# Scheduling of the running row-maximum updates in the attention score loop

A Trainium2 kernel in Tile, reviewed for correctness before it was run.

## The reference

~~~python
import numpy as np
import jax
import jax.numpy as jnp
def _softmax(x, axis=-1):
    return jax.nn.softmax(x, axis=axis)
def _gelu(x):
    return jax.nn.gelu(x, approximate=True)
def _silu(x):
    return jax.nn.silu(x)
def _sigmoid(x):
    return jax.nn.sigmoid(x)
def _layernorm(x, axis=-1, eps=1e-05):
    m = jnp.mean(x, axis=axis, keepdims=True)
    v = jnp.var(x, axis=axis, keepdims=True)
    return (x - m) / jnp.sqrt(v + eps)
def _scatter_add(tgt, idx, src, axis=0):
    return tgt.at[idx].add(src)
def _segment_sum(src, seg, n):
    return jax.ops.segment_sum(src, seg, n)
kernel_name = 'mk_prb_d1_jaxref_r2_013e1a'
def setup_inputs(seed: int=0):
    np.random.seed(seed)
    _w = jnp.asarray
    def _L0_attn_setup():
        import jax, jax.numpy as jnp
        import numpy as np
        H = 2048
        D = H // 4
        key = jax.random.key(seed)
        k1, k2, k3, k4, k5 = jax.random.split(key, 5)
        x = jax.random.normal(k1, (4, 2048, H), dtype=jnp.float32)
        s_in = 1.0 / np.sqrt(H)
        Wqkv = jax.random.normal(k2, (H, 3 * D), dtype=jnp.float32) * s_in
        bqkv = jax.random.normal(k3, (3 * D,), dtype=jnp.float32) * 0.01
        Wo = jax.random.normal(k4, (D, H), dtype=jnp.float32) * (1.0 / np.sqrt(D))
        bo = jax.random.normal(k5, (H,), dtype=jnp.float32) * 0.01
        return {'x': x, 'Wqkv': Wqkv, 'bqkv': bqkv, 'Wo': Wo, 'bo': bo}
    _L0_attn_in = _L0_attn_setup()
    def _L0_ffn_setup():
        import jax, jax.numpy as jnp
        import numpy as np
        IN_F = 2048
        OUT_F = 2048
        RANK = 8
        NUM_EXPERTS = 64
        TOP_K = 16
        ROUTER_DIM = 16
        ALPHA = 32
        SCALING = ALPHA / TOP_K
        BOTTLENECK = NUM_EXPERTS * RANK
        key = jax.random.key(seed)
        ks = jax.random.split(key, 5)
        x = jax.random.normal(ks[0], (4, 2048, IN_F), dtype=jnp.float32)
        bound_a = float(np.sqrt(6.0 / IN_F))
        A_w = jax.random.uniform(ks[1], (BOTTLENECK, IN_F), jnp.float32, -bound_a, bound_a)
        B_w = jax.random.normal(ks[2], (OUT_F, BOTTLENECK), dtype=jnp.float32) * 0.02
        Wq_w = jax.random.normal(ks[3], (ROUTER_DIM, IN_F), dtype=jnp.float32) * 0.02
        keys = jax.random.normal(ks[4], (NUM_EXPERTS, ROUTER_DIM), dtype=jnp.float32) * 0.01
        return {'x': x, 'A_w': A_w, 'B_w': B_w, 'Wq_w': Wq_w, 'keys': keys}
    _L0_ffn_in = _L0_ffn_setup()
    _d = {'L0_attn_x': _L0_attn_in['x'], 'L0_attn_Wqkv': _L0_attn_in['Wqkv'], 'L0_attn_bqkv': _L0_attn_in['bqkv'], 'L0_attn_Wo': _L0_attn_in['Wo'], 'L0_attn_bo': _L0_attn_in['bo'], 'L0_ffn_A_w': _L0_ffn_in['A_w'], 'L0_ffn_B_w': _L0_ffn_in['B_w'], 'L0_ffn_Wq_w': _L0_ffn_in['Wq_w'], 'L0_ffn_keys': _L0_ffn_in['keys']}
    _x0 = _d['L0_attn_x']
    _d['L0_attn_x'] = jax.random.normal(jax.random.fold_in(jax.random.key(seed), 1), (2, 2048, 2048), dtype=_x0.dtype)
    del _x0
    return _d
def reference(L0_attn_x, L0_attn_Wqkv, L0_attn_bqkv, L0_attn_Wo, L0_attn_bo, L0_ffn_A_w, L0_ffn_B_w, L0_ffn_Wq_w, L0_ffn_keys):
    def _L0_attn_ref(x, Wqkv, bqkv, Wo, bo):
        import jax, jax.numpy as jnp
        import numpy as np
        H = 2048
        D = H // 4
        B, S, C = x.shape
        d = C // 4
        qkv = jnp.einsum('bsc,cf->bsf', x, Wqkv) + bqkv
        qkv = qkv.reshape(B, S, 3, d)
        q, k, v = (qkv[:, :, 0], qkv[:, :, 1], qkv[:, :, 2])
        scale = 1.0 / jnp.sqrt(jnp.float32(d)).astype(x.dtype)
        attn = jnp.einsum('bqd,bkd->bqk', q, k) * scale
        attn = jax.nn.softmax(attn, axis=-1)
        out = jnp.einsum('bqk,bkd->bqd', attn, v)
        return jnp.einsum('bqd,dc->bqc', out, Wo) + bo
    def _L0_ffn_ref(x, A_w, B_w, Wq_w, keys):
        import jax, jax.numpy as jnp
        import numpy as np
        IN_F = 2048
        OUT_F = 2048
        RANK = 8
        NUM_EXPERTS = 64
        TOP_K = 16
        ROUTER_DIM = 16
        ALPHA = 32
        SCALING = ALPHA / TOP_K
        BOTTLENECK = NUM_EXPERTS * RANK
        q = jnp.einsum('bsd,rd->bsr', x, Wq_w)
        scores = jnp.einsum('bsr,er->bse', q, keys)
        top_vals, top_idx = jax.lax.top_k(scores, TOP_K)
        top_w = jax.nn.softmax(top_vals, axis=-1)
        gate = jnp.sum(jax.nn.one_hot(top_idx, NUM_EXPERTS, dtype=top_w.dtype) * top_w[..., None], axis=-2)
        z = jnp.einsum('bsd,nd->bsn', x, A_w)
        z = z.reshape(*z.shape[:-1], NUM_EXPERTS, RANK)
        z_gated = (z * gate[..., None]).reshape(*z.shape[:-2], BOTTLENECK)
        out = jnp.einsum('bsn,on->bso', z_gated, B_w) * SCALING
        return out
    x = L0_attn_x
    xn = _layernorm(x, axis=-1)
    x = x + _L0_attn_ref(xn, L0_attn_Wqkv, L0_attn_bqkv, L0_attn_Wo, L0_attn_bo) + _L0_ffn_ref(xn, L0_ffn_A_w, L0_ffn_B_w, L0_ffn_Wq_w, L0_ffn_keys)
    return x
_drawn_inputs = setup_inputs
def setup_inputs(seed=0):
    import zlib
    import numpy as np
    out = dict(_drawn_inputs(seed))
    spreads = {}
    factors = {'L0_attn_bqkv': 5.802, 'L0_attn_bo': 5.737}
    for name, (base, spread) in spreads.items():
        noise = np.random.default_rng([zlib.crc32(name.encode()), seed]).standard_normal(out[name].shape)
        drawn = base * np.exp(spread * noise) if base else spread * noise
        out[name] = jnp.asarray(drawn.astype(out[name].dtype))
    for name, factor in factors.items():
        out[name] = (out[name] * factor).astype(out[name].dtype)
    return out
~~~

## The kernel before

This version passed the check below.

Parts that the change does not touch are left out, as marked.

~~~python
from contextlib import ExitStack
import concourse.bass as bass
import concourse.tile as tile
from concourse import mybir
from concourse.masks import make_identity
from concourse._compat import with_exitstack
F32 = mybir.dt.float32
FR = mybir.dt.float32r
AF = mybir.ActivationFunctionType
ALU = mybir.AluOpType
AX = mybir.AxisListType
PSUM = bass.MemoryType.PSUM
DRAM = bass.MemoryType.DRAM
P = 128
C = 2048
NCH = C // P
D = 512
ND = D // P
NE = 64
RANK = 8
RD = 16
TOPK = 16
T = 512
NT = T // P
VH = (D + RD) // 2
EPS = 1e-5
SCALE = 1.0 / (512.0 ** 0.5)
LOW = -3.0e38
def raw(ap):
    return ap.bitcast(F32)
class Ring:
    def __init__(self, pool, *tags):
        self.pool, self.tags, self.n = pool, tags, 0
    def __call__(self, shape, dtype, name):
# ... lines 35 to 39 left out
        whole = self.pool.tile([shape[0], n], dtype, name=name, tag=t, bufs=1)
# ... lines 41 to 46 left out
PASSES = ((1, 0), (0, 1), (0, 0))
@with_exitstack
def attn_ffn_kernel(ctx: ExitStack, tc, x, xT, wq, wv, wob, bqk, bv, bo, keysT, out):
    nc = tc.nc
    NTOK = x.shape[0]
    SEQ = 2048
    NB = NTOK // T
    BPB = SEQ // T
    NK = SEQ // P
    HC = NCH // 2
    NFP = 6
    dram = ctx.enter_context(tc.tile_pool(name="scratch", bufs=1, space=DRAM))
    const = ctx.enter_context(tc.tile_pool(name="const", bufs=1))
    sb = ctx.enter_context(tc.tile_pool(name="sb", bufs=1))
    psum = ctx.enter_context(tc.tile_pool(name="psum", bufs=1, space=PSUM))
# ... lines 62 to 71 left out
    for tag, words in order:
        sb.tile([P, words], F32, name=f"slot{tag}", tag=tag, bufs=1)
    banks = list(range(7))
    def acc(n=None):
        if n is None:
            n = banks.pop(0)
            banks.append(n)
        return psum.tile([P, T], F32, name="acc", tag=f"acc{n}", bufs=1)
    def misc(shape=None):
        return psum.tile(shape or [P, T], F32, name="misc", tag="misc", bufs=1)
    ident = const.tile([P, P], F32, name="ident")
    make_identity(nc, ident)
    nhalf = const.tile([P, NT], F32, name="nhalf")
# ... lines 85 to 100 left out
    def scratch(name, n):
        return [dram.tile([P, 2, T], F32, name=f"{name}{j}") for j in range(n)]
    q_d, k_d = ([scratch(f"{c}_d{i}_", 2) for i in range(NB)] for c in "qk")
    qs_d = [scratch(f"qs_d{j}_", 4) for j in range(NB // 2)]
    kp_d = [
        [dram.tile([P, 2, n, 2, 2, P], F32, name=f"kp_d{kb}_{s}") for s, n in enumerate((2, 2, 2, 1))]
# ... lines 107 to 109 left out
    oz_d = [dram.tile([2, ND, P, T], F32, name=f"oz_d{i}") for i in range(NB)]
    sq_d = [[dram.tile([P, HC * P], F32, name=f"sq_d{k}_{fp}") for fp in range(NFP)] for k in range(4)]
    sv_d = [[dram.tile([P, HC // 2, VH], F32, name=f"sv_d{k}_{g}") for g in range(2)] for k in range(4)]
    tw_d = [[dram.tile([P, 2, 2, T], F32, name=f"tw_d{p}_{kk}") for kk in range(ND)] for p in range(2)]
# ... lines 114 to 116 left out
    def store(dst, src):
        pending.append((dst, src))
    def flush():
        for dst, src in pending:
# ... lines 121 to 135 left out
    bv_sb = const.tile([P, ND], F32, name="bv_sb")
    kblk = const.tile([P, NT, NE], F32, name="kblk")
    bqk_sb = const.tile([P, 2 * ND], F32, name="bqk_sb")
# ... lines 139 to 144 left out
    def rstd(dst, var, n):
        ve = const.tile([P, NT], F32, name="ve", bufs=2)
# ... lines 147 to 156 left out
    def stats_steps(i, r, cols, out):
# ... lines 158 to 166 left out
        def rows(k):
            t, c = divmod(k, per)
            if k == 0:
                v["mv"] = const.tile([P, NT, 2], F32, name="mv", bufs=2)
                for n in range(len(r.tags) - 2):
                    load(n)
            if c == 0:
                v["st"] = const.tile([P, 4, 6], F32, name="st6", bufs=2)
# ... lines 175 to 177 left out
        def chain():
            mr = v["mr"] = const.tile([P, 2, NT], F32, name="mr", bufs=2)
            nc.vector.tensor_copy(mr[:, 0, :], v["mv"][:, :, 0])
            rstd(mr[:, 1, :], v["mv"][:, :, 1], NT)
        def spread_out():
            pt = misc([2 * NT, P])
            nc.tensor.transpose(pt, v["mr"].rearrange("p a t -> p (a t)"), ident)
            ts = const.tile([2 * NT, P], F32, name="ts", bufs=1)
            nc.scalar.copy(ts, pt)
            sd = dram.tile([2 * NT, P], F32, name=f"sd{i}")
# ... lines 188 to 196 left out
    def norm(i, mb):
        xn = []
        for c in range(NCH):
# ... lines 200 to 205 left out
            split_lo(xh[:, 1, :], xc, xh[:, 0, :])
            xn.append(xh)
        return xn
    def weights(src, shape, eng=None, queue=None, ring=None):
# ... lines 210 to 234 left out
    def router_in():
        qr = const.tile([P, NT, 32], F32, name="qr", bufs=1)
# ... lines 237 to 260 left out
    def first_block():
        xs0 = [r_xs, r_xs, r_xs] + [big(j) for j in range(16, 21)]
        xn = [r_xh([P, 2, T], FR, "xh") for c in range(NCH)]
        rows, mv = {}, const.tile([P, NT, 2], F32, name="mv", bufs=2)
        rs = const.tile([P, NT], F32, name="rs")
        nm = const.tile([P, NT], F32, name="nm")
# ... lines 267 to 275 left out
        def normal(t):
            st = const.tile([P, 4, 6], F32, name="st6", bufs=2)
# ... lines 278 to 326 left out
        def pieces(n):
            with behind("row", "nm", "mul"):
                while len(wh) < n:
                    eng = nc.gpsimd if 2 <= len(wh) < 5 else None
                    wh.append(wv_piece(0, len(wh), eng, ring=r_w0))
        pieces(1)
        turn(0, 0, 2)
# ... lines 334 to 376 left out
    def choose(qT):
# ... lines 378 to 385 left out
        m8 = const.tile([P, NT, 2, 8], F32, name="m8")
# ... lines 387 to 396 left out
        sm = const.tile([P, NT], F32, name="sm")
# ... lines 398 to 404 left out
    def gates(i, wk):
# ... lines 406 to 412 left out
        gd = dram.tile([NE, RANK, T], F32, name=f"gd{i}")
# ... lines 414 to 441 left out
    def ftile(i, f, xn, gx, then=None):
# ... lines 443 to 446 left out
        for ch in range(2):
            w = r_wu([P, HC, P], F32, "wu")
            last["sp"] = nc.sync.dma_start(w.rearrange("p k f -> p (k f)"), wq[fh, ch, 2 * kind + n])
            whole.append(w)
            for c4 in range(2):
                ws = w[:, 4 * c4 : 4 * c4 + 4, :]
# ... lines 453 to 485 left out
    PHASES = ("P1", "P2", "P6", "P5", "P3", "P7", "P4")
    WHERE = {"P1": (0, 0), "P2": (0, 1), "P4": (1, 1), "P5": 0, "P6": 1, "P7": 2, "P3": 3}
    GROUPS = ((10, 11, 12, 13), (16, 17, 18, 19), (20, 21, 0, 1), (2, 3, 4, 5))
    T_SLOTS = (14, 15, 30, 31, 22, 23, 24, 36, 34, 35, 32, 33)
    PAIRS = range(1, NB // 2)
    NCP = HC // 2
    xg, tsp, gfs, stat_steps = {}, {}, {}, {}
    ITEMS = {
# ... lines 494 to 616 left out
    XU, YU, XV, YV = {}, {}, {}, {}
    def phase_out(j, ph, it, ps, qr, gx):
        i0, i1 = 2 * j, 2 * j + 1
        if it == "V":
            t_of = [(t, p[:, :VH]) for t, p in enumerate(ps)]
            X_, Y_ = XV, YV
# ... lines 623 to 646 left out
        for n, p in t_of:
            if ph == "P1":
                nc.scalar.copy(x_at(n), p)
            elif ph == "P2":
                result(i0, 0, n, p, x_at(n))
            elif ph == "P6":
                nc.vector.tensor_tensor(x_at(n), x_at(n), p, ALU.add)
            elif ph == "P5":
                nc.vector.tensor_tensor(y_at(n), x_at(n), p, ALU.add)
            elif ph == "P3":
                result(i1, 0, n, p, y_at(n))
            elif ph == "P7":
                result(i1, 1, n, p, y_at(n))
                nc.vector.tensor_tensor(x_at(n), x_at(n), p, ALU.add)
            else:
                result(i0, 1, n, p, x_at(n))
    def phase(j, ph, n):
# ... lines 664 to 669 left out
        for m, it in enumerate(ITEMS[ph]):
            with behind("sp"):
                for st in loads.pop(0) if loads else []:
                    st()
            ps = [acc() for t in range(NT)] if it == "V" else acc()
            for g in range(2 if it == "V" else 1):
                w = ready.pop(n)
                n += 1
                if it != "V":
# ... lines 679 to 714 left out
    QO = ("P1", "P7", "P2", "P6", "P4", "P5", "P3")
    NPAIR = NB // 2
    NKS = NK // 2
# ... lines 718 to 726 left out
    MADE = ("P1", "P2", "P4", "P5", "P7", "P6", "P3")
    def key_steps(kb, d):
# ... lines 729 to 736 left out
        def out(n=2):
            for k in range(min(n, len(outs))):
                nc.sync.dma_start(*outs.pop(0))
        def one(n):
            a00, a01, a10, a11 = (quad(a, h) for a in range(2) for h in range(2))
# ... lines 742 to 760 left out
            if not two:
                outs.append((dst[:, n % 2], raw(st)))
            elif n % 2:
                outs.append((dst, raw(v["st"])))
            elif n == 6:
                outs.append((dst[:, 0], raw(st)))
        return load, [lambda n=n: one(n) for n in range(7)] + [out]
    KEYS = {}
# ... lines 769 to 816 left out
        qop[j, QO[n]] = hi, lo
    def key_load(i):
        if 2 * i >= NPAIR * NKS * 7:
            return
        t = r_kt([P, 2, 2, 2, P], FR, "kt")
        for o in range(2):
            k, step = seq[2 * i + o]
            j, m = divmod(k, NKS)
            kb = j // 2 * BPB + m // 2
            n = MADE.index(step)
            last["sp"] = nc.sync.dma_start(raw(t[:, o]), kp_d[kb][n // 2][:, :, n % 2, m % 2])
            kop[2 * i + o] = t[:, o]
    xn, qr = first_block()
    tile_of = lambda fp, fh: ND * (fp // 2) + 2 * fh + fp % 2
    for i in range(2):
        if i:
            s2 = stats_steps(2, r_xs, 1024, mbs)
            qr = values(i, xn, s2)
        nxt, gx, held, vsum = None, {}, {}, None
        pairs = [(0, True), (1, False), (2, True), (3, False), (4, True), (5, False)]
        if i:
            pairs = [(1, True), (0, False), (3, True), (2, False), (5, True), (4, False)]
        order = [(fp, fh, summed) for fp, summed in pairs for fh in range(2)]
        todo = {}
        if i == 0:
            s1 = stats_steps(1, r_xs, 1024, mbs)
            todo = {3 + k: s1[2 * k : 2 * k + 2] for k in range(4)}
            todo |= {7: s1[8:9], 8: s1[9:]}
        else:
            s3, q = stats_steps(3, r_xs, 1024, mbs), x_steps(1, 0, 0)
            todo = {1 + k: s3[2 * k : 2 * k + 2] for k in range(4)}
            todo |= {0: s2[8:9], 5: s3[8:9] + q[1][:1], 6: s3[9:] + q[1][1:2], 7: q[1][2:]}
            todo[1] = s2[9:] + todo[1]
            todo[3] = q[0] + todo[3]
        for k, (fp, fh, summed) in enumerate(order):
            f = tile_of(fp, fh)
            with behind("pe"):
                if k == 1:
                    qT = router(qr)
                if k == 2:
                    wk = choose(qT)
                if k == 4:
                    gf = gates(i, wk)
            if f >= 2 * ND:
                gx[f - 2 * ND] = gate(gf, f - 2 * ND)
            with behind("sp", "pe", "store"):
                for st in todo.get(k, []):
                    st()
            if k == 3 * ND - 1 and i == 0:
                nxt = norm(1, mbs[1])
            if k == 8 and i:
                r_t = big(*T_SLOTS)
            if (i, k) in ((0, 6), (1, 2), (1, 6), (1, 10)):
                m = 0 if i == 0 else 1 + k // 4
                vsum = m, value_sums_in(m)
            held[fh] = ftile(i, f, xn, gx)
            if k >= 8 and i:
                split_steps(1, "P1", 0, 0)[k - 8]()
            if fh == 1 and summed:
                flat = lambda w: w.rearrange("p k f -> p (k f)")
                four_sums(*(flat(w) for w in held[0] + held[1]), lambda n: sq_d[n][fp])
            if fh == 1 and vsum:
                value_sums(*vsum)
                vsum = None
        xn = nxt
    r_ph = wide(0, 1, 2, 3, 4, 5)
    r_pw = wide(8, 9, 7)
    r_xr = half(6, 7, 8)
    r_xu = big(6, 7, 8)
    r_xv = wide(6)
    r_yv = mid(2, 3)
    r_vs = mid(0, 1)
    r_ev = big(27, 28, 29, 9)
    fetch(0)
    fetch(1)
    n = 0
    for b in range(4, NB):
        stat_steps[b] = stats_steps(b, r_xr, 512, mbs)
    for j in PAIRS:
        for ph in PHASES:
            if j == PAIRS[-1] and ph == "P4":
                sA, sB, sC, sD = GROUPS
                r_qt = big(*sC, *sD, *sA, *sB)
                r_kt = big(*T_SLOTS[:3], 25, 26)
                r_vs = r_ev
            n = phase(j, ph, n)
    flush()
    free = [f"B{j}" for j in (*T_SLOTS[3:], 27, 28, 29, 9, 6, 7, 8)] + ["G7", "G8", "G6"]
    r_M = half(0, 1)
    r_mt = half(2)
    r_mq = half(3)
    r_mbc = half(4, 5)
    r_L = half(6)
    r_rl = half(7)
    r_ot = half(8)
    r_oo = mid(0, 1, 2, 3)
    ot_ = {}
    r_ll = mid(3)
    r_tp = mid(0, 1, 2, 3)
    r_ph = wide(0, 1, 2)
    r_vt = wide(3, 4, 5, 9)
    ks = {"R": mid(0, 1, 2, 3), "st": wide(0, 1, 2), "n": 2}
    S, tag_of, mbc, pt_, M, L, av, rl_, vt_, lsum = {}, {}, {}, {}, {}, {}, {}, {}, {}, {}
    ones = mid(2)([P, P], F32, "ones")
    nc.vector.memset(ones, 1.0)
    onesr = const.tile([P, P], FR, name="onesr")
    nc.scalar.copy(onesr, ones)
    NQ = T // 32
    mr32 = const.tile([P, 32], F32, name="mr32")
    with behind("dve"):
        nc.vector.memset(mr32, 0.0)
    mrT = const.tile([P, 32], F32, name="mrT")
    mhl = const.tile([32 + NQ, 32], FR, name="mhl")
    with behind("dve"):
        nc.vector.memset(raw(mhl), 0.0)
    pick = const.tile([32 + NQ, NQ], F32, name="pick")
    with behind("dve"):
        nc.vector.tensor_tensor(
            pick, ident[: 32 + NQ, :NQ], ident[: 32 + NQ, 32 : 32 + NQ], ALU.add
        )
    def unit(blk, m):
        t = free.pop(0)
        tag_of[blk, m] = t
        S[blk, m] = Ring(sb, t)([P, 2, T], F32, "sp")
        return S[blk, m]
    def greatest(blk, m, a):
        u = S[blk, m]
        if m:
            nc.vector.tensor_tensor(M[blk], M[blk], u[:, a, :], ALU.max)
        elif blk in M:
            M[blk] = r_M([P, T], F32, "M")
            nc.vector.tensor_tensor(M[blk], u[:, 0, :], u[:, 1, :], ALU.max)
        else:
            M[blk] = None
    bank, later = {}, []
    def seed(k):
        b = bank["U"] = acc(5 - 4 * (k < NKS and k % 2))
        if k < 2:
            nc.tensor.matmul(b, bank["k"], bank["q"], start=True, stop=True)
        last["copy"] = nc.scalar.copy(b, bank["P1"])
    def score(g):
        k, step = seq[g]
        j, m = divmod(k, NKS)
        b0, b1 = 2 * j, 2 * j + 1
        more = step not in ("P1", "P7")
        if step == "P6":
            bank["U0"] = bank["U"]
        name = {"P2": "P1", "P4": "P7", "P6": "U0", "P5": "U0", "P3": "U0"}.get(step, step)
        if not more:
            bank[step] = acc((4 if step == "P1" else 6) - 4 * (k < NKS and k % 2))
        ps = bank[name]
        st, mv = kop.pop(g), qop[j, step]
        for d in range(2):
            for i, (a, c) in enumerate(PASSES):
                last["pe"] = nc.tensor.matmul(
                    ps, st[:, d, a, :], mv[c][:, d, :],
                    start=not more and d == 0 and i == 0, stop=d == 1 and i == 2,
                    skip_group_check=more,
                )
        def tt(*ops):
            last["add"] = nc.vector.tensor_tensor(*ops)
        def copy(*ops):
            last["copy"] = nc.scalar.copy(*ops)
        if later:
            greatest(*later.pop())
        if step == "P1":
            bank["k"], bank["q"] = st[:, 0, 0, :], mv[0][:, 0, :]
            if k < NKS:
                seed(k)
        elif step == "P7":
            copy(unit(b1, m)[:, 1, :], ps)
        elif step == "P2":
            copy(unit(b0, m)[:, 0, :], ps)
            later.append((b0, m, 0))
        elif step == "P6":
            copy(S[b0, m][:, 1, :], ps)
        elif step == "P4":
            tt(S[b0, m][:, 1, :], S[b0, m][:, 1, :], ps, ALU.add)
            greatest(b0, m, 1)
        elif step == "P5":
            tt(S[b1, m][:, 1, :], S[b1, m][:, 1, :], ps, ALU.add)
            greatest(b1, m, 1)
        elif step == "P3":
            copy(S[b1, m][:, 0, :], ps)
            later.append((b1, m, 0))
            if NKS <= k + 1 < NPAIR * NKS:
                seed(k + 1)
    def maxes(blk):
        mt = r_mt([P, T], F32, "mt")
        nc.vector.transpose(mt, M[blk])
        nc.vector.tensor_reduce(
            mr32[:, :NQ], mt.rearrange("p (a i) -> p a i", i=32), AX.X, ALU.max
        )
        nc.vector.transpose(mrT, mr32)
        m16 = const.tile([NQ, 32], F32, name="m16", bufs=2)
        nc.vector.tensor_tensor(m16, mrT[:NQ], mrT[32 : 32 + NQ], ALU.max)
        nc.vector.tensor_tensor(m16, m16, mrT[64 : 64 + NQ], ALU.max)
        nc.vector.tensor_tensor(m16, m16, mrT[96 : 96 + NQ], ALU.max)
        nc.vector.tensor_copy(mhl[:NQ], m16)
        nc.vector.tensor_tensor(mhl[32 : 32 + NQ], m16, raw(mhl[:NQ]), ALU.subtract)
        mq = r_mq([32 + NQ, NQ, 32], FR, "mq")
        last["mq"] = nc.vector.tensor_tensor(
            mq,
            raw(mhl).unsqueeze(1).to_broadcast([32 + NQ, NQ, 32]),
            pick.unsqueeze(2).to_broadcast([32 + NQ, NQ, 32]),
            ALU.mult,
        )
        M[blk] = mq
    def spread(blk):
        pm = misc()
        nc.tensor.matmul(
            pm, onesr[: 32 + NQ], M[blk].rearrange("p a i -> p (a i)"), start=True, stop=True
        )
        mbc[blk] = r_mbc([P, T], F32, "mbc")
        nc.scalar.copy(mbc[blk], pm)
    blocks = range(NB)
    def soft(c, part=None):
        if c >= NB * NK:
            return
        if part is None:
            for part in range(3):
                soft(c, part)
            return
        blk, k = blocks[c // NK], c % NK
        u = S[blk, k // 2]
        if part == 0 and k % 2 == 0:
            nc.vector.tensor_tensor(
                u, u, mbc[blk].unsqueeze(1).to_broadcast([P, 2, T]), ALU.subtract
            )
        if part == 1 and k % 2 == 0:
            nc.scalar.activation(u, u, AF.Exp, scale=SCALE)
        if part < 2:
            return
        e = u[:, k % 2, :]
        ph = r_ph([P, 2, T], FR, "ph")
        split_hi(ph[:, 0, :], e)
        split_lo(ph[:, 1, :], e, ph[:, 0, :])
        pt_[c] = ph
        if k == 1:
            L[blk] = r_L([P, T], F32, "L")
            nc.vector.tensor_tensor(L[blk], u[:, 0, :], e, ALU.add)
        elif k > 1:
            nc.vector.tensor_tensor(L[blk], L[blk], e, ALU.add)
        if k % 2:
            free.append(tag_of[blk, k // 2])
        if k == NK - 1:
            lh, ll = r_ot([P, T], FR, "ls"), r_ll([P, T], FR, "ls")
            split_hi(lh, L[blk])
            split_lo(ll, L[blk], lh)
            lsum[blk] = lh, ll
    def load_v(c):
        if c >= NB * NK:
            return
        blk, k = blocks[c // NK], c % NK
        vt = vt_[c] = r_vt([P, 2, D], FR, "vt")
        last["sp"] = nc.sync.dma_start(raw(vt), v_d[blk // BPB * BPB + k // NT][k % NT])
    def weigh(n):
        c, d = divmod(n, ND)
        blk, k = blocks[c // NK], c % NK
        if d == 0:
            load_v(c + 3)
        if d < 3:
            soft(c + 2, d)
        if k == 0:
            av[blk, d] = acc(d)
        vt, ph = vt_[c], pt_[c]
        product(
            av[blk, d], lambda a: vt[:, a, d * P : (d + 1) * P], lambda b: ph[:, b, :],
            k == 0, k == NK - 1,
        )
        if k == NK - 1 and d == 1:
            lh, ll = lsum[blk]
            with behind("pe"):
                pl = misc()
                nc.tensor.matmul(pl, onesr, ll, start=True, stop=False)
                nc.tensor.matmul(pl, onesr, lh, start=False, stop=True)
            rl_[blk] = r_rl([P, T], F32, "rl")
            nc.vector.reciprocal(rl_[blk], pl)
        if k == NK - 1:
            ot = ot_[blk, d] = r_oo([P, T], F32, "ot")
            nc.scalar.copy(ot, av[blk, d])
            if d == ND - 1:
                for d in range(ND):
                    ot = ot_[blk, d]
                    nc.vector.tensor_tensor(ot, ot, rl_[blk], ALU.mult)
                    nc.scalar.activation(ot, ot, AF.Identity, bias=bv_sb[:, d : d + 1])
                    nc.sync.dma_start(oz_at(blk, 1, d), ot)
    STEPS = ("P1", "P2", "P6", "P5", "P3", "P7", "P4")
    TH = 256
    NH = T // TH
    NA = TH // P
    tw, S_, U, xo, bo_bc = {}, {}, {}, {}, {}
    X = {}
    def combos(p, kk):
        v = {}
        tt = nc.vector.tensor_tensor
        def load():
            for h in range(2):
                for c in range(2):
                    v[h, c] = r_tp([P, T], F32, "tp")
                    nc.sync.dma_start(v[h, c], wob[:, h * ND + kk, 2 * p + c, :])
        def sums():
            tt(v[0, 0], v[0, 1], v[0, 0], ALU.subtract)
            tt(v[0, 1], v[1, 1], v[0, 1], ALU.subtract)
            tt(v[1, 1], v[1, 1], v[0, 0], ALU.subtract)
            tt(v[1, 0], v[1, 1], v[1, 0], ALU.subtract)
        def out():
            for at, (a, b) in zip(((0, 0), (1, 1), (1, 0), (0, 1)), ((0, 0), (0, 1), (1, 0), (1, 1))):
                nc.sync.dma_start(tw_d[p][kk][:, a, b, :], v[at])
        return [load, sums, out]
    def moving(p, step, kk):
        small = p == 1 and (2 * STEPS.index(step) + kk // 2) % 4 > 1
        def load():
            n = 2 * p
            if small:
                ws = tw[p, step, kk] = [r_wo1([P, T], F32, "wo") for k in range(2)]
            else:
                ws = tw[p, step, kk] = r_wo([P, 2, T], F32, "wo")
                ws = [ws[:, k, :] for k in range(2)] if step not in ("P1", "P2", "P3") else ws
            if step in ("P1", "P2", "P3"):
# ... lines 1137 to 1187 left out
        S_[q, step] = (hi, lo)
    def load_bo(p):
        t = r_bo([P, 2, T], F32, "bo_bc")
        nc.sync.dma_start(
            t.rearrange("p a t -> p (a t)"), bo[:, 2 * p * T : (2 * p + 2) * T].to_broadcast([P, 2 * T])
        )
        for c in range(2):
            bo_bc[p, c] = t[:, c, :]
    def rows(q, t, a):
        j, h = divmod(q % (NB // 2 * NH), NH)
        r0 = (2 * j + a) * T + h * TH + t * P
        return slice(r0, r0 + P)
    def cols(q, c):
        n = 2 * (q // (NB // 2 * NH)) + c
        return slice(n * T, (n + 1) * T)
    def residual(q, t, a, c):
        xs = r_xo([P, T], F32, "xo")
        nc.sync.dma_start(xs, x[rows(q, t, a), cols(q, c)])
        nc.gpsimd.tensor_tensor(xs, xs, bo_bc[q // (NB // 2 * NH), c], ALU.add)
        xo[q, t, a, c] = xs
    def finish(q, t, a, c, ps, op=ALU.add):
        xs = xo[q, t, a, c]
        nc.vector.tensor_tensor(xs, xs, ps, op)
        nc.sync.dma_start(out[rows(q, t, a), cols(q, c)], xs)
    def multiply(q, step, t, ps=None):
        p = q // (NB // 2 * NH)
        sl = slice(t * P, (t + 1) * P)
        more = ps is not None
        ps = ps if more else acc()
        for kk in range(ND):
            st, mv = S_[q, step], tw[p, step, kk]
            for n, (a_, b_) in enumerate(PASSES):
                nc.tensor.matmul(
                    ps, st[a_][:, kk, sl], mv[b_],
                    start=not more and kk == 0 and n == 0, stop=kk == ND - 1 and n == 2,
                    skip_group_check=more,
                )
        return ps
    def combine(q, step, t, ps):
        if step == "P1":
            if t == 0:
                uv[0] = r_u([P, NA, T], F32, "u")
            u = U[q, t] = uv[0][:, t, :]
            last["act"] = nc.scalar.copy(u, ps)
            return
        u = U[q, t]
        if step == "P2":
            finish(q, t, 0, 0, ps)
        elif step == "P6":
            nc.vector.tensor_tensor(u, u, ps, ALU.add)
        elif step == "P5":
            if t == 0:
                uv[1] = r_u([P, NA, T], F32, "u")
            v = uv[1][:, t, :]
            nc.vector.tensor_tensor(v, u, ps, ALU.add)
            for a in range(2):
                nc.gpsimd.tensor_tensor(xo[q, t, a, 1], xo[q, t, a, 1], v, ALU.add)
        elif step == "P3":
            finish(q, t, 0, 1, ps)
        elif step == "P7":
            nc.vector.tensor_tensor(u, u, ps, ALU.add)
            nc.gpsimd.tensor_tensor(xo[q, t, 1, 0], xo[q, t, 1, 0], u, ALU.add)
            finish(q, t, 1, 1, ps)
        elif step == "P4":
            finish(q, t, 1, 0, ps, ALU.subtract)
    NG = NB // 2 * NH
    uv = {}
    jobs = [(q, step) for q in range(2 * NG) for step in STEPS]
    def ahead(n):
        if n >= len(jobs):
            return
        q, step = jobs[n]
        if step == "P1":
            load_x(q % NG)
        sums(q, step)
        if step != "P6" or q == 0:
            if step == "P5" and q:
                split(q, "P6")
            split(q, step)
    NG1 = NKS * 7
    NW = 2 * NK * ND
    total = NPAIR * NG1
    begin = [NG1 * (j + 1) + (9 if j in (0, NPAIR - 1) else 6) for j in range(NPAIR)]
    side = {}
    def deal(g, steps, every=1):
        for k, st in enumerate(steps):
            side.setdefault(g + k * every, []).append(st)
    def keys(k, g, load):
        first, steps = key_steps(k // 2, k % 2)
        deal(load, [first])
        deal(g, steps)
    def spaced(g, steps):
        for k, st in enumerate(steps):
            deal(g + (0, 3, 4)[k % 3] + 5 * (k // 3), [st])
    for n in range(3):
        keys(8 + n, 5 + 14 * n, 14 * n)
    def small_ring():
        ks.update(R=mid(0, 1), st=mid(2, 3), n=1)
    r_qs = wide(3, 4, 5, 9)
    for g, st in zip((2, 6, 8, 12, 16, 18), query_steps(1, r_qs)):
        deal(g, [st])
    deal(NG1 + 2, [small_ring])
    for n, g in (
        (11, NG1 + 6), (12, NG1 + 18), (13, NG1 + 48), (14, 2 * NG1 + 9), (15, 2 * NG1 + 19)
    ):
        keys(n, g, g - 2)
    spaced(NG1 + 36, query_steps(2, r_tp))
    spaced(2 * NG1 + 35, query_steps(3, r_tp))
    slots = [2 * NG1 + 45, 2 * NG1 + 50] + [3 * NG1 + k for k in (7, 12, 17, 22, 38, 43)]
    for k, g in enumerate(slots):
        spaced(g, combos(k // ND, k % ND))
    for j in range(1, NPAIR):
        loads, splits = (
            [lambda j=j, n=n, f=f: f(j, n) for n in range(7)] for f in (query_load, query_split)
        )
        for n in range(7):
            g = NG1 * j - (14, 7, 5, 4, 3, 2, 1)[n]
            if j > 1:
                deal(g, [loads[n], splits[n]], (5, 3)[n > 0])
            else:
                g = (44, 49, 51, 52, 53, 54, 55)[n]
                if n < 4:
                    deal(30 + 4 * n, [lambda n=n: query_load(1, n, r_qs)])
                else:
                    deal(g, [loads[n]])
                deal(g if n < 4 else g + 4, [splits[n]])
    deal(begin[0] - 8, [lambda c=c: load_v(c) for c in range(3)])
    deal(begin[0] - 3, [lambda c=c: soft(c) for c in range(2)])
    done = 0
    last["add"] = last["dve"]
    for g in range(begin[-1]):
        if g < total:
            score(g)
            if g % 2:
                key_load(g // 2 + 4)
        elif later:
            greatest(*later.pop())
        j, n = divmod(g, NG1)
        for st in side.get(g, []):
            with behind("sp", "copy", "add"):
                st()
        if j and j <= NPAIR:
            if n == 2:
                maxes(2 * j - 1)
            if n in (2, 4):
                with behind("pe"):
                    spread(2 * j - 2 + n // 4)
        if n == NG1 - 2 and j < NPAIR:
            maxes(2 * j)
        for i in range(NPAIR - 1):
            if begin[i] <= g < begin[i + 1]:
                to = NW * i + NW * (g + 1 - begin[i]) // (begin[i + 1] - begin[i])
                while done < to:
                    weigh(done)
                    done += 1
    kt_, qt_ = list(r_kt.tags), list(r_qt.tags)
    a_, b_ = ([tag_of[blk, m] for m in range(NKS)] for blk in blocks[-2:])
    sp_ = [t for t in free if t not in a_]
    ph_, vt2_ = list(r_ph.tags), list(r_vt.tags)
    assert len(sp_) == 3
    def slots_of(*tags):
        return Ring(sb, *tags)
    r_wo = slots_of(*kt_[:2])
    r_wo1 = mid(0, 1, 2, 3)
    r_x = slots_of(*a_[:6])
    r_s = slots_of(*kt_[2:], *sp_[:2], a_[6])
    r_u = slots_of(a_[7], *b_[:2])
    r_bo = slots_of(sp_[2], vt2_[3])
    slots = [*qt_, *b_[2:], *ph_, *vt2_[:3]]
    r_tm = [slots_of(*slots[4 * n : 4 * n + 4]) for n in range(len(STEPS))]
    r_xo = half(0, 1, 2, 3, 4, 5, 6, 7)
    half_of = {}
    while done < NW * NPAIR:
        weigh(done)
        done += 1
        c, d = divmod(done - NW * (NPAIR - 1), ND)
        if d == 0 and 1 <= c <= 18:
            k, part = (c - 1) // 2, (c - 1) % 2
            if part == 0:
                if k < 8:
                    half_of[k] = moving(0, STEPS[k // 2], 2 * (k % 2))
                    with behind("sp"):
                        half_of[k][0]()
            elif k:
                half_of[k - 1][1]()
        if d == 0 and c == 18:
            load_bo(0)
        if d == 0 and c in (20, 24, 28):
            ahead(c // 4 - 5)
    more = [moving(1, step, kk) for step in STEPS for kk in range(0, ND, 2)]
    at = [-3, -2, -1, 0, 1, 2, 2, 3, 4, 5, 6, 7, 7, 8, 9, 10, 11]
    for q in range(2 * NG):
        p = q // NG
        for t in range(NA):
            residual(q, t, 0, 0)
        bank = {}
        for n, step in enumerate(STEPS):
            if q == 0 and 1 <= n <= 3:
                for kk in range(0, ND, 2):
                    for part in moving(0, STEPS[n + 3], kk):
                        part()
            if n < 3:
                for t in range(NA):
                    residual(q, t, *((0, 1), (1, 1), (1, 0))[n])
            for t in range(NA):
                ps = multiply(q, step, t, bank.get(t) if step == "P2" else None)
                if step == "P1":
                    bank[t] = ps
                combine(q, step, t, ps)
            ahead(7 * q + n + 3)
            if q == NG - 1 and n == 0:
                load_bo(1)
            while at and at[0] <= n + 7 * q - 7 * (NG - 1):
                at.pop(0)
                k = 14 - len(at)
                if k > 0:
                    with behind("act"):
                        more[k - 1][1]()
                if k < 12:
                    more[k + 2][0]()
def kernel(**inputs):
    import numpy as np
    import concourse.bacc as bacc
    from concourse.bass_utils import run_bass_kernel_spmd
    x = np.ascontiguousarray(inputs["L0_attn_x"]).reshape(-1, C)
    ntok = x.shape[0]
    wqkv = np.asarray(inputs["L0_attn_Wqkv"])
    bqkv = np.asarray(inputs["L0_attn_bqkv"])
    a_t = np.asarray(inputs["L0_ffn_A_w"]).T
    b_t = np.asarray(inputs["L0_ffn_B_w"]).T
    wq_t = np.asarray(inputs["L0_ffn_Wq_w"]).T
    stat = np.concatenate([wqkv[:, : 2 * D], a_t], axis=1)
    stat = stat.reshape(2, NCH // 2, P, 3, 2, 2, P).transpose(4, 0, 3, 5, 2, 1, 6)
    stat = stat.reshape(2, 2, 6, P, NCH // 2 * P)
    vr = np.concatenate([wq_t, wqkv[:, 2 * D :]], axis=1)
    vr = vr.reshape(2, NCH // 2, P, 2, VH).transpose(3, 0, 2, 1, 4)
    ob = np.concatenate([np.asarray(inputs["L0_attn_Wo"]), b_t], axis=0)
    ob = ob.reshape(2, 2, 2, P, C // T, T).transpose(3, 1, 0, 2, 4, 5)[:, :, ::-1]
    ob = ob.reshape(P, 2 * ND, C // T, T)
    data = {
        "x": x,
        "xT": x.T,
        "wq": stat,
        "wv": vr,
        "wob": ob,
        "bqk": bqkv[: 2 * D].reshape(2 * ND, P).T,
        "bv": bqkv[2 * D :].reshape(ND, P).T,
        "bo": np.asarray(inputs["L0_attn_bo"]).reshape(1, C),
        "keysT": np.asarray(inputs["L0_ffn_keys"]).T,
    }
    data = {f"in_{k}": np.ascontiguousarray(v) for k, v in data.items()}
    nc = bacc.Bacc("TRN2", target_bir_lowering=False, num_devices=1, dynamic_dma_scratch_size=1024)
    args = [nc.dram_tensor(k, v.shape, mybir.dt.from_np(v.dtype), kind="ExternalInput").ap() for k, v in data.items()]
    args.append(nc.dram_tensor("out_y", (ntok, C), F32, kind="ExternalOutput").ap())
    with tile.TileContext(nc) as tc:
        attn_ffn_kernel(tc, *args)
    r = run_bass_kernel_spmd(nc, [data], core_ids=[0])
    return np.asarray(r.results[0]["out_y"]).reshape(np.asarray(inputs["L0_attn_x"]).shape)
~~~

## The change

The score loop evacuates some PSUM results with a ScalarE copy and then folds the copied half into a running maximum on VectorE. This version tags each postponed maximum with the step that produced it and issues it two steps later instead of one. VectorE then has less reason to wait at the head of its queue for a copy that has only just been issued. A small helper, `maxima(g)`, drains the list in order, both inside `score` and in the steps after the last score.

~~~diff
--- before.py
+++ after.py
@@ -948,8 +948,11 @@
             nc.vector.tensor_tensor(M[blk], u[:, 0, :], u[:, 1, :], ALU.max)
         else:
             M[blk] = None
     bank, later = {}, []
+    def maxima(g):
+        while later and later[0][0] <= g - 2:
+            greatest(*later.pop(0)[1:])
     def seed(k):
         b = bank["U"] = acc(5 - 4 * (k < NKS and k % 2))
         if k < 2:
             nc.tensor.matmul(b, bank["k"], bank["q"], start=True, stop=True)
@@ -976,19 +979,18 @@
         def tt(*ops):
             last["add"] = nc.vector.tensor_tensor(*ops)
         def copy(*ops):
             last["copy"] = nc.scalar.copy(*ops)
-        if later:
-            greatest(*later.pop())
+        maxima(g)
         if step == "P1":
             bank["k"], bank["q"] = st[:, 0, 0, :], mv[0][:, 0, :]
             if k < NKS:
                 seed(k)
         elif step == "P7":
             copy(unit(b1, m)[:, 1, :], ps)
         elif step == "P2":
             copy(unit(b0, m)[:, 0, :], ps)
-            later.append((b0, m, 0))
+            later.append((g, b0, m, 0))
         elif step == "P6":
             copy(S[b0, m][:, 1, :], ps)
         elif step == "P4":
             tt(S[b0, m][:, 1, :], S[b0, m][:, 1, :], ps, ALU.add)
@@ -997,9 +999,9 @@
             tt(S[b1, m][:, 1, :], S[b1, m][:, 1, :], ps, ALU.add)
             greatest(b1, m, 1)
         elif step == "P3":
             copy(S[b1, m][:, 0, :], ps)
-            later.append((b1, m, 0))
+            later.append((g, b1, m, 0))
             if NKS <= k + 1 < NPAIR * NKS:
                 seed(k + 1)
     def maxes(blk):
         mt = r_mt([P, T], F32, "mt")
@@ -1319,10 +1321,10 @@
         if g < total:
             score(g)
             if g % 2:
                 key_load(g // 2 + 4)
-        elif later:
-            greatest(*later.pop())
+        else:
+            maxima(g)
         j, n = divmod(g, NG1)
         for st in side.get(g, []):
             with behind("sp", "copy", "add"):
                 st()
~~~

## The check

The check is the build for the chip, then a run in the instruction-level simulator with its race detector on. The run must end, and the outputs must be finite and agree with the reference within bounds. The ways it can end:

A. it passes
B. a data race: two accesses to the same memory (SBUF, PSUM or DRAM) that nothing orders, a PSUM bank conflict among them
C. a semaphore race: a wait that different increments can meet, or an increment or clear that is not ordered with a wait and can change what the wait sees
D. deadlock or hang: instructions wait on each other for ever, whether the build finds the cycle, the simulator stops, or the run times out
E. NaN or inf turns up in an output or on the way
F. wrong values: finite, but they differ from the reference by more than the check allows
G. a read of memory that was never written or still holds another tile's data, or an access out of bounds
H. the build refuses the kernel: no space, an operand or instruction that the hardware rules do not allow, or a check of the builder such as low-precision accumulation
I. the chip stops the program with an error

## The review, before the run

The change moves only when `greatest(blk, m, 0)` is emitted, for the halves written by P2 and P3. No address, shape, bank or operand changes. The questions are whether each postponed maximum still precedes every consumer of `M[blk]`, and whether `S[blk, m]` still holds raw scores when it is read.

**Order of steps.** `seq` is in a part left out, so its order is inferred.
- P2 uses `bank["P1"]`, P4 uses `bank["P7"]`, and P5 and P3 use `U0`. At P3, `seed(k + 1)` reads `bank["P1"]`, which must already hold P1 of the next `k`.
- The query-split schedule has a gap of two between its P7 and P2 entries.
- Both fit `QO` order with P3(k) and P1(k+1) exchanged, and for k = 0 to 6 P3(k) and P7(k+1) too: P7 at 7k+1 (7k for k = 1 to 7), P2 at 7k+2, P6 at 7k+3, P4 at 7k+4, P5 at 7k+5, P1(k+1) at 7k+6 and P3(k) at 7k+7 (7k+8 for k = 0 to 6).
- The final P3 is at 223, since no P1 follows it.

**Even block against `maxes(2 * j)` at n = 54.** The last P2 of a pair is at n = 51. It drains when `later[0][0] <= g - 2`, so at n = 53, inside P4's `score`. P4's own `greatest(b0, m, 1)` follows. Both precede n = 54.

**Odd block against `maxes(2 * j - 1)` at n = 2.** This is the tightest place.
- The last P3 of a pair falls on n = 0 of the next pair, so its maximum is now emitted at n = 2 instead of n = 1.
- In that trip `score(g)` runs `maxima(g)` first, and `if n == 2: maxes(2 * j - 1)` comes after it in the loop body. The margin is zero steps, but the order is right.
- A P3 one step later would drain at n = 3. By then `M[blk] = mq` has replaced the [128, 512] tile, and the operands would no longer match in shape. The inferred order excludes this, but `seq` is unseen, so this deserves the least trust.

**Tail.** P3 at 223 drains at 225 through `else: maxima(g)`. The loop runs to `begin[-1]` = 233, and `maxes(7)` is at 224 + 2 = 226. The list is empty in time.

**First use of M.**
- For b0, m = 0, the postponed call at step 4 sets `M[blk] = None`. P4's call then allocates the tile and takes the maximum of both halves, which are complete by then.
- For b1, P5 at step 5 sets None, and the postponed call at step 9 (10 in pair 0) allocates. The next user of `M[b1]` is P5 of m = 1 at step 12, so None is never used as an operand.

**List contents.** P2's entry lives from 7k+2 to 7k+4, and P3's from 7k+7 to 7k+9 (7k+8 to 7k+10 for k = 0 to 6). The drain precedes the append in `score`, so from pair 1 on the list never holds two; in pair 0 it can hold two, and they are drained in order. `pop(0)[1:]` restores the three arguments.

**Life of S.** `soft` subtracts `mbc` in place, and the tag returns to `free` only there. `mbc` comes from `spread`, which follows `maxes`. For pair 0, `soft` starts at 62, well after 54 and 58. A maximum can therefore not read exponentials or a recycled unit.

**M slots.** `r_M` alternates two tags. The odd block's next tile is first written at n = 9, after the transpose in `maxes` at n = 2 has read its predecessor. The even block's next tile is first written at n = 4, and its predecessor was read at n = 54 of the previous pair. No slot cycle appears.

**Synchronisation.** Tile tracks copy to maximum, maximum to maximum, and maximum to transpose by their operands. `greatest` sets no `last` entry, so the `behind("sp", "copy", "add")` edges stay anchored to the same instructions. No semaphore is hand-written here.

**PSUM.** `greatest` reads only SBUF. The copies and adds that empty the banks, and the bank choices in `seed` and `score`, are unchanged.

**`mq` on its single slot.** `maxes(2 * j - 1)` is still traced before `spread(2 * j - 2)`, as in the passing version.

**Numerics.** Maximum is exact and does not depend on order, so the values are unchanged.

Chances: A 0.91, B 0.01, C 0.005, D 0.025, E 0.005, F 0.01, G 0.01, H 0.02, I 0.005.

Forecast: A

## The result

The version passed the check. It also gave the right result on a Trainium2 chip.

## An earlier try

An earlier version of this change was refused by the build:

~~~text
AssertionError: tensor_tensor partition size mismatch: AP[0] has 48 partitions, AP[2] has 128 partitions
  line 1443, in kernel: attn_ffn_kernel(tc, *args)
  line 1320, in attn_ffn_kernel: score(g)
  line 981, in score: greatest(*later.pop(0))
  line 945, in greatest: nc.vector.tensor_tensor(M[blk], M[blk], u[:, a, :], ALU.max)
~~~

From that version to this one:

~~~diff
--- before.py
+++ after.py
@@ -943,18 +943,21 @@
         u = S[blk, m]
         if m:
             nc.vector.tensor_tensor(M[blk], M[blk], u[:, a, :], ALU.max)
         elif blk in M:
             M[blk] = r_M([P, T], F32, "M")
             nc.vector.tensor_tensor(M[blk], u[:, 0, :], u[:, 1, :], ALU.max)
         else:
             M[blk] = None
     bank, later = {}, []
+    def maxima(g):
+        while later and later[0][0] <= g - 2:
+            greatest(*later.pop(0)[1:])
     def seed(k):
         b = bank["U"] = acc(5 - 4 * (k < NKS and k % 2))
         if k < 2:
             nc.tensor.matmul(b, bank["k"], bank["q"], start=True, stop=True)
         last["copy"] = nc.scalar.copy(b, bank["P1"])
     def score(g):
         k, step = seq[g]
         j, m = divmod(k, NKS)
         b0, b1 = 2 * j, 2 * j + 1
@@ -971,40 +974,39 @@
                 last["pe"] = nc.tensor.matmul(
                     ps, st[:, d, a, :], mv[c][:, d, :],
                     start=not more and d == 0 and i == 0, stop=d == 1 and i == 2,
                     skip_group_check=more,
                 )
         def tt(*ops):
             last["add"] = nc.vector.tensor_tensor(*ops)
         def copy(*ops):
             last["copy"] = nc.scalar.copy(*ops)
-        if len(later) > 1:
-            greatest(*later.pop(0))
+        maxima(g)
         if step == "P1":
             bank["k"], bank["q"] = st[:, 0, 0, :], mv[0][:, 0, :]
             if k < NKS:
                 seed(k)
         elif step == "P7":
             copy(unit(b1, m)[:, 1, :], ps)
         elif step == "P2":
             copy(unit(b0, m)[:, 0, :], ps)
-            later.append((b0, m, 0))
+            later.append((g, b0, m, 0))
         elif step == "P6":
             copy(S[b0, m][:, 1, :], ps)
         elif step == "P4":
             tt(S[b0, m][:, 1, :], S[b0, m][:, 1, :], ps, ALU.add)
             greatest(b0, m, 1)
         elif step == "P5":
             tt(S[b1, m][:, 1, :], S[b1, m][:, 1, :], ps, ALU.add)
             greatest(b1, m, 1)
         elif step == "P3":
             copy(S[b1, m][:, 0, :], ps)
-            later.append((b1, m, 0))
+            later.append((g, b1, m, 0))
             if NKS <= k + 1 < NPAIR * NKS:
                 seed(k + 1)
     def maxes(blk):
         mt = r_mt([P, T], F32, "mt")
         nc.vector.transpose(mt, M[blk])
         nc.vector.tensor_reduce(
             mr32[:, :NQ], mt.rearrange("p (a i) -> p a i", i=32), AX.X, ALU.max
         )
         nc.vector.transpose(mrT, mr32)
@@ -1314,20 +1316,20 @@
     deal(begin[0] - 8, [lambda c=c: load_v(c) for c in range(3)])
     deal(begin[0] - 3, [lambda c=c: soft(c) for c in range(2)])
     done = 0
     last["add"] = last["dve"]
     for g in range(begin[-1]):
         if g < total:
             score(g)
             if g % 2:
                 key_load(g // 2 + 4)
-        elif later:
-            greatest(*later.pop(0))
+        else:
+            maxima(g)
         j, n = divmod(g, NG1)
         for st in side.get(g, []):
             with behind("sp", "copy", "add"):
                 st()
         if j and j <= NPAIR:
             if n == 2:
                 maxes(2 * j - 1)
             if n in (2, 4):
                 with behind("pe"):
~~~

## Why

The change decides only when `greatest(blk, m, 0)` is emitted for the halves copied by P2 and P3. It needs every such call to come before `maxes(blk)`, which ends with `M[blk] = mq`. From then on `M[blk]` is no longer the [128, 512] running maximum. It is a tile of `[32 + NQ, NQ, 32]`, that is 48 partitions.

**The earlier try shows this deadline.** It drained with `if len(later) > 1:`, so inside `score` an entry left the list only after a second one had joined it. The contents of `seq` are left out, so the step numbers here are the order inferred from the code.
- In pair 0, P2 of unit m falls on 7m+2 and P3 on 7m+8, except for m = 7, where it falls on 7m+7 = 56.
- The last P2 of pair 0, m = 7, is appended at g = 51. The P3 from 50 is popped at 52, and the P2 then waits alone until the next P3 joins it at 56. It is popped at 57.
- `maxes(2 * j)` runs at n = `NG1 - 2` = 54, so `M[0]` is already the 48-partition tile.
- The call takes the `if m:` branch, and the build refuses it: "AP[0] has 48 partitions, AP[2] has 128 partitions".

The traceback agrees in the branch taken, the partition count and the caller `score(g)`. It does not print `g`.

**The present drain depends on age.** `while later and later[0][0] <= g - 2:` needs no second entry.
- Even block: the P2 from 51 is folded in at 53. P4's own maximum follows in that trip, and `maxes` comes at 54.
- Odd block: the last P3 is at 56, which is n = 0 of the next pair. It drains at 58 inside `score(g)`. In the same trip, further down the loop body, `if n == 2:` calls `maxes(2 * j - 1)`.
- Last pair: P3 is at 223 and drains at 225 through `else: maxima(g)`. `maxes(7)` is at 226, and the loop runs to 232.

**Slips that would break it (none run).** With `g - 3` the odd block's maximum would move to n = 3, and the same partition check would refuse the kernel. Calling `maxes(2 * j - 1)` above `score(g)` in that trip would do the same. Without the `else` branch the last entry would never leave the list, and no shape check would see it. The last block's maximum would then miss one half of one unit. The shift also appears in the sum that normalises, so apart from rounding it cancels unless `Exp` overflows; a comparison of values could pass.

**Data under the postponed read.** `S[blk, m]` is overwritten by `soft`, which needs `mbc[blk]` from `spread`, which follows `maxes`. The postponed read is traced before that, and Tile tracks the overlap by operand. The first unit is safe as well. For block 1, P5 sets `M` to None at 5, the postponed call allocates at 10, and the next use is at 12.

**What the evidence does not settle.** `seq` and `behind` are left out. The passing build does show that no late call with m above 0 met the 48-partition tile, because that raises an error. No timing is shown, so whether the longer delay helps is open.

## On a chip

The chip run also gave the right result, so for that run the simulator's verdict held on silicon. At n = 2 of each later pair the transpose in `maxes` now reads `M[blk]` in the same trip in which a VectorE maximum writes it; the Trainium skill, page "VectorE: DVE Perf Modes", says program order alone does not make such a read safe on trn2. It rests on the wait that Tile derives from the operands.

## The review in hindsight

The forecast was right. The deciding step was to set each drain against its `maxes` call with numbers: 53 before 54, and 58 in the same trip as `maxes(2 * j - 1)` but earlier in the body.

The review also named the failure that would follow a missed deadline: "By then `M[blk] = mq` has replaced the [128, 512] tile, and the operands would no longer match in shape." The earlier try failed in exactly that way, with 48 partitions against 128, though in its case the inferred order puts the even block first.

Leaving its least trust with the unseen `seq` was fair. The inferred order explains both the refusal and the pass, though neither run prints step numbers.

One thing it could have added is that the failure has a silent form. It closed the tail by counting, but did not say that an entry never drained would raise no error and that softmax would largely hide it.

## What to carry to other kernels

When work is postponed through a list, count the latest trip at which each entry can leave it and compare that with the trip at which its target is consumed or rebound, including the order inside a shared trip. A drain that waits for a second entry has a delay set by the next producer. In the earlier try that carried a maximum past its deadline, while a drain by age kept it within two steps. Look hardest at the last entry of each group and at the tail of the loop.
